# A change to a kernel

A Trainium2 kernel in raw Bass. Each change is traced through the code before it is run; then its result is given, and at the end why.

## The inputs

From the reference program:

~~~python
kernel_name = 'mk_macaron_d1_jaxref_r8_5de910'
_drawn_inputs = setup_inputs
def setup_inputs(seed: int=0):
    np.random.seed(seed)
    _w = jnp.asarray
    def _L0_attn_setup():
        import jax, jax.numpy as jnp
        import numpy as np
        BATCH, SEQ, D_MODEL, STATE_DIM = (8, 256, 128, 128)
        def _cayley_circulant_eigenvalues(a_params, n):
            half_n = n // 2
            a_full = jnp.zeros((n,), dtype=a_params.dtype)
            a_full = a_full.at[1:half_n].set(a_params[:half_n - 1])
            a_full = a_full.at[half_n + 1:].set(-a_params[:half_n - 1][::-1])
            omega = jnp.fft.fft(a_full).imag
            w2 = omega * omega
            denom = 1.0 + w2
            return ((1.0 - w2) / denom + 1j * (-2.0 * omega / denom)).astype(jnp.complex64)
        key = jax.random.key(seed)
        k1, k2, k3, k4 = jax.random.split(key, 4)
        u = jax.random.normal(k1, (BATCH, SEQ, D_MODEL), dtype=jnp.float32)
        a_params = jax.random.normal(k2, (STATE_DIM // 2,), dtype=jnp.float32) * 0.1
        B_w = jax.random.normal(k3, (STATE_DIM, D_MODEL), dtype=jnp.float32) / np.sqrt(D_MODEL).astype(np.float32)
        C_w = jax.random.normal(k4, (D_MODEL, STATE_DIM), dtype=jnp.float32) / np.sqrt(STATE_DIM).astype(np.float32)
        D = jnp.zeros((D_MODEL,), dtype=jnp.float32)
        return {'u': u, 'a_params': a_params, 'B_w': B_w, 'C_w': C_w, 'D': D}
    _L0_attn_in = _L0_attn_setup()
    def _L0_ffn_setup():
        import jax, jax.numpy as jnp
        import numpy as np
        B, S, D = (4, 256, 128)
        E = 8
        F = 512
        T = B * S
        CAP = 160
        key = jax.random.key(seed)
        k1, k2, k3, k4 = jax.random.split(key, 4)
        inputs = jax.random.normal(k1, (B, S, D), dtype=jnp.float32)
        gate_w = jax.random.normal(k2, (D, E), dtype=jnp.float32) / np.sqrt(D)
        w1 = jax.random.normal(k3, (E, D, F), dtype=jnp.float32) / np.sqrt(D)
        w2 = jax.random.normal(k4, (E, F, D), dtype=jnp.float32) / np.sqrt(F)
        return {'inputs': inputs, 'gate_w': gate_w, 'w1': w1, 'w2': w2}
    _L0_ffn_in = _L0_ffn_setup()
    _d = {'L0_attn_u': _L0_attn_in['u'], 'L0_attn_a_params': _L0_attn_in['a_params'], 'L0_attn_B_w': _L0_attn_in['B_w'], 'L0_attn_C_w': _L0_attn_in['C_w'], 'L0_attn_D': _L0_attn_in['D'], 'L0_ffn_gate_w': _L0_ffn_in['gate_w'], 'L0_ffn_w1': _L0_ffn_in['w1'], 'L0_ffn_w2': _L0_ffn_in['w2']}
    _x0 = _d['L0_attn_u']
    _d['L0_attn_u'] = jax.random.normal(jax.random.fold_in(jax.random.key(seed), 1), (8, 512, 128), dtype=_x0.dtype)
    del _x0
    return _d
def setup_inputs(seed=0):
    import zlib
    import numpy as np
    out = dict(_drawn_inputs(seed))
    spreads = {'L0_attn_D': (0.0, 0.8)}
    factors = {}
    for name, (base, spread) in spreads.items():
        noise = np.random.default_rng([zlib.crc32(name.encode()), seed]).standard_normal(out[name].shape)
        drawn = base * np.exp(spread * noise) if base else spread * noise
        out[name] = jnp.asarray(drawn.astype(out[name].dtype))
    for name, factor in factors.items():
        out[name] = (out[name] * factor).astype(out[name].dtype)
    return out
~~~

## The kernel

This version passes the check below. Parts that the changes do not touch are left out, as marked.

~~~python
import concourse.bass as bass
from concourse import mybir
from contextlib import ExitStack
def macaron_moe_ssm_kernel(nc, x_in, x_turned, a_params, b_w, c_w_turned, d_skip, gate_w, w1, w2,
                           const_center, const_early, const_late, out):
    F32, F16, BF16, I16, I32, U32 = (mybir.dt.float32, mybir.dt.float16, mybir.dt.bfloat16, mybir.dt.int16,
                                     mybir.dt.int32, mybir.dt.uint32)
    ALU, ACT, AX = mybir.AluOpType, mybir.ActivationFunctionType, mybir.AxisListType.X
    NB, SEQ, D = x_in.shape
    E, _, F = w1.shape
    P = 128
    T = NB * SEQ
    TB = SEQ // P
    NT = T // P
    CAP = 160
    SLOTS = E * CAP
    NS = SLOTS // P
    FC = F // P
    HC = FC // 2
# ... lines 20 to 29 stand in the diff
    EPS = 1e-5
    ctx = ExitStack()
    with ctx:
        def sb(name, shape, dt=F32):
# ... lines 34 to 36 left out
        banks = ctx.enter_context(nc.psum_tensor("bank", [P, 8, 512], F32))
        bank = [banks[:, i, :] for i in range(8)]
        center = sb("center", [P, P])
# ... lines 40 to 46 left out
        tri_less_one, rev, iota_place, iota_strip, token_code = part(P), part(E), part(SW), part(NSTRIP), part(NT)
# ... lines 48 to 52 left out
        token_half = sb("token_half", [P, NT], F16)
        strip_no = sb("strip_no", [P, NSTRIP, NT], I16)
        place_no = sb("place_no", [P, SW, NT], I16)
        warm_in = sb("warm_in", [P, SEQ], BF16)
        ones_bf = sb("ones_bf", [P, P], BF16)
        restart = [[sb(f"restart{n}_{k}", [P, E, (b1 - b0) * TB], BF16) for k, (b0, b1) in enumerate(PIECES[n])]
                   for n in range(2)]
        eps = sb("eps", [P, 1])
        par = sb("par", [P // 2, 1])
# ... lines 62 to 66 left out
        w1s = sb("w1s", [P, E, F])
        w2s = sb("w2s", [P, E, FC, D])
        xt = sb("xt", [P, T])
        x1 = sb("x1", [P, NT, D])
        x2 = sb("x2", [P, NT, D])
# ... lines 72 to 85 left out
        split_i = sb("split_i", [P, 2, NT], I16)
        hot_place = sb("hot_place", [P, SW, NT], F16)
        hot_strip = sb("hot_strip", [P, NSTRIP, NT], F16)
        hot_tok = sb("hot_tok", [P, NSTRIP, NT], F16)
# ... lines 90 to 111 left out
        ct = sb("ct", [P, TB + 1])
        st = sb("st", [P, TB + 1])
        c4 = sb("c4", [P, P + 1])
        s4 = sb("s4", [P, P + 1])
# ... lines 116 to 150 left out
        d_early, d_late, d_gate, d_par, d_bw, d_cw, d_dcol = (sem(f"d_{n}") for n in
                                                             ("early", "late", "gate", "par", "bw", "cw", "dcol"))
        d_w1 = [sem(f"d_w1_{i}") for i in range(2)]
        d_w2 = [sem(f"d_w2_{i}") for i in range(2)]
        d_xt = [sem(f"d_xt{b}") for b in range(NB)]
        d_x1 = [sem(f"d_x1_{b}") for b in range(NB)]
# ... lines 157 to 166 left out
        def piece(n, k):
            return n * len(PIECES[0]) + k
# ... lines 169 to 173 left out
        def rank_in(n, wd):
            return (bank[2][:, 0:wd * E], bank[2][:, P:P + wd * E])[n].rearrange("p (e t) -> p e t", e=E)
        def hot_parts(n, k):
            t0, t1 = (b * TB for b in PIECES[n][k])
            return [(t0, (t0 + t1) // 2), ((t0 + t1) // 2, t1)] if n == 0 else [(t0, t1)]
        def parts_before(n, k):
            return sum(len(hot_parts(m, j)) for m in range(2) for j in range(len(PIECES[m])) if (m, j) < (n, k))
        marked, ranked, rank_read, hot, placed, indexed = (sem(n) for n in ("marked", "ranked", "rank_read", "hot",
                                                                            "placed", "indexed"))
        w1c_ps, w1c_sb = sem("w1c_ps"), sem("w1c_sb")
        rated, slotT_ps, slotT_sb, slot_logits = (sem(n) for n in ("rated", "slotT_ps", "slotT_sb", "slot_logits"))
        gsd_r, lg_r, pe_r = (sem(n) for n in ("gsd_r", "lg_r", "pe_r"))
        h_ps, h_sb, eo_ps, eo_sb, row_ps, row_sb = (sem(n) for n in ("h_ps", "h_sb", "eo_ps", "eo_sb", "row_ps",
                                                                     "row_sb"))
        svar, ssd_r, srs_r, u_r = (sem(n) for n in ("svar", "ssd_r", "srs_r", "u_r"))
        uT_ps, uT_sb, b_ps, va_r, vb_r, j_ps, z_r = (sem(n) for n in ("uT_ps", "uT_sb", "b_ps", "va_r", "vb_r", "j_ps",
# ... lines 190 to 206 stand in the diff
            sp.dma_start(center[:, :], const_center).then_inc(d_center, 16)
            for b in range(NB):
                sp.dma_start(xt[:, b * SEQ:(b + 1) * SEQ], x_turned[:, b * SEQ:(b + 1) * SEQ]).then_inc(d_xt[b], 16)
# ... lines 210 to 220 stand in the diff
            sp.wait_ge(d_scatter, 16 * NS)
            for b in range(NB):
                sp.dma_start(x1[:, b * TB:(b + 1) * TB, :], tiles(x1_dram, b)).then_inc(d_x1[b], 16)
            for b in range(NB):
                sp.wait_ge(x2_r, b + 1)
                sp.dma_start(tiles(out_rows, b), x2[:, b * TB:(b + 1) * TB, :]).then_inc(d_out, 16)
            sp.wait_ge(d_out, 16 * NB)
            sp.wait_ge(d_scatter, 16 * NS * 2)
        @block.gpsimd
        def _(pool):
            links = [0]
            def link(ins):
                links[0] += 1
                ins.then_inc(pool_chain, 1)
                pool.wait_ge(pool_chain, links[0])
            nc.gpsimd.memset(eps[:, :], EPS).then_inc(eps_set, 1)
            for n in range(2):
                for mask in restart[n]:
                    link(nc.gpsimd.memset(mask[:, :, :], 1.0))
# ... lines 240 to 243 left out
            nc.gpsimd.tensor_copy(strip_no[:, :, :], iota_strip.unsqueeze(2).broadcast_to([P, NSTRIP, NT]))
            nc.gpsimd.tensor_copy(token_half[:, :], token_code).then_inc(pool_set, 1)
            nc.gpsimd.memset(xg[:, :, :], 0.0).then_inc(pool_set, 1)
            def gather(n):
                pool.wait_ge(indexed, n + 1)
                pool.wait_ge(pool_set, 3)
                if n == 1:
                    pool.wait_ge(d_out, 16 * NB)
# ... lines 252 to 265 left out
            gather(0)
            scatter(0)
            gather(1)
            scatter(1)
# ... lines 270 to 277 stand in the diff
            nc.scalar.copy(place_no[:, :, :], iota_place.unsqueeze(2).broadcast_to([P, SW, NT])).then_inc(place_set, 1)
            for k, (b0, b1) in enumerate(TURNED):
                rows = (b1 - b0) * Q
                act.wait_ge(lgT_ps, k + 1)
                nc.scalar.copy(lgT[0:rows, k, :], bank[2 + k][0:rows, :]).then_inc(lgT_sb, 1)
# ... lines 283 to 304 stand in the diff
                    nc.scalar.copy(xcT[:, j * P:(j + 1) * P],
                                   bank[j % 2][:, 0:P]).then_inc(slotT_sb, 1)
                def relu(e):
                    for half in range(2):
                        act.wait_ge(h_ps, n * 2 * E + 2 * e + half + 1)
                        if e >= 2:
                            act.wait_ge(eo_ps, n * E + e - 1)
                        nc.scalar.activation(hT[:, e % 2, half * HC:(half + 1) * HC, :],
                                             bank[4 + half][:, 0:HC * CAP]
                                             .rearrange("p (c s) -> p c s", c=HC), ACT.Relu).then_inc(h_sb, 1)
# ... lines 315 to 320 stand in the diff
                        nc.scalar.activation(table_load[:, 1:2], eps[:, 0:1], ACT.Exp)
                    elif kind == "e":
                        act.wait_ge(lg_r, n + 1)
                        nc.scalar.activation(pe_[:, :, :], lg[:, :, :], ACT.Exp).then_inc(pe_r, 1)
# ... lines 325 to 328 left out
            nc.scalar.copy(bkT[:, :, :], bank[0].rearrange("p (k n) -> p k n", k=TB))
            nc.scalar.copy(kall[:, 0:2 * PITCH], bank[1][:, 0:2 * PITCH])
            nc.scalar.copy(kall[:, 2 * PITCH:4 * PITCH], bank[6][:, 0:2 * PITCH])
            nc.scalar.copy(own[:, 0:PITCH], bank[1][:, 0:PITCH])
            nc.scalar.copy(own[:, PITCH:OWN], gate_c[:, 0:E]).then_inc(fin_sb, 1)
# ... lines 334 to 336 left out
            def normalise(b):
# ... lines 338 to 340 left out
                for c in range(TB):
                    ins = nc.scalar.activation(u[:, b % 2, c, :], x1[:, b * TB + c, :], ACT.Identity,
                                               scale=srs[:, b, c:c + 1])
                ins.then_inc(u_r, 1)
            def copy_uT(b):
# ... lines 346 to 348 left out
                nc.scalar.copy(uT[:, b % 2, :], bank[0]).then_inc(uT_sb, 1)
            def copy_s(b):
# ... lines 351 to 353 left out
                nc.scalar.copy(s_in[:, b % 2, :], bank[2][:, 0:P]).then_inc(s_sb, 1)
# ... lines 355 to 360 left out
            for i in range(NB):
# ... lines 362 to 366 left out
                if i + 3 < NB:
# ... lines 368 to 370 left out
        def _(dve):
            links = [0]
            def link(ins):
                links[0] += 1
                ins.then_inc(dve_chain, 1)
                dve.wait_ge(dve_chain, links[0])
# ... lines 377 to 379 left out
            link(V.memset(gate_c[:, :], 0.0))
# ... lines 381 to 383 left out
            V.tensor_scalar(above_bf[:, :], tri_less_one, -1.0, None, ALU.mult)
            V.scalar_tensor_tensor(under_bf[:, :], tri_less_one, 1.0, ident, ALU.add, ALU.subtract).then_inc(rank_set, 1)
            def eigenvalues():
# ... lines 387 to 389 left out
                link(V.tensor_tensor(om[:, 1:2], om[:, 0:1], om[:, 0:1], ALU.mult))
                link(V.tensor_scalar(om[:, 2:3], om[:, 1:2], 1.0, None, ALU.add))
                link(V.reciprocal(om[:, 3:4], om[:, 2:3]))
                link(V.tensor_scalar(om[:, 2:3], om[:, 1:2], -1.0, 1.0, ALU.mult, ALU.add))
                V.memset(ct[:, 0:1], 1.0)
                V.memset(st[:, 0:1], 0.0)
                V.tensor_tensor(ct[:, 1:2], om[:, 2:3], om[:, 3:4], ALU.mult)
                link(V.scalar_tensor_tensor(st[:, 1:2], om[:, 0:1], -2.0, om[:, 3:4], ALU.mult, ALU.mult))
            def double(c, s, first, last):
                for level in range(first, last):
                    m = 1 << level
                    V.tensor_scalar(tmp[:, 0, 0:m], s[:, 1:m + 1], s[:, m:m + 1], None, ALU.mult)
                    link(V.tensor_scalar(tmp[:, 1, 0:m], c[:, 1:m + 1], s[:, m:m + 1], None, ALU.mult))
                    V.scalar_tensor_tensor(c[:, m + 1:2 * m + 1], c[:, 1:m + 1], c[:, m:m + 1], tmp[:, 0, 0:m],
# ... lines 404 to 415 stand in the diff
                dve.wait_ge(d_dcol, 16)
                V.tensor_scalar(skip[:, 0:D], ident, dcol[:, 0:1], None, ALU.mult)
                V.tensor_scalar(skip[:, D:PITCH], gate_c[:, 0:E], dcol[:, 0:1], None, ALU.mult).then_inc(skip_set, 1)
            def turned_tables(k0, k1):
                dve.wait_ge(tables, 3)
                for k in range(k0, k1):
                    link(V.tensor_scalar(turned[:, 0:D], bq[:, :], st[:, k:k + 1], None, ALU.mult))
                    link(V.scalar_tensor_tensor(bk[:, k, :], bk[:, 0, :], ct[:, k:k + 1], turned[:, 0:D],
                                                ALU.mult, ALU.subtract))
                    link(V.tensor_scalar(turned[:, :], g2[:, :], st[:, k:k + 1], None, ALU.mult))
                    ins = V.scalar_tensor_tensor(gall[:, TB - 1 - k, :], g1, ct[:, k:k + 1], turned[:, :],
                                                 ALU.mult, ALU.subtract)
                    ins.then_inc(rows_set, 1)
                    dve.wait_ge(rows_set, k)
            def rate(logits_in, t0, wd):
                ts = slice(t0, t0 + wd)
                def by_batch(a):
                    return a.rearrange("p (b c) e -> p b c e", c=TB)
                link(V.reduce_max(top[:, ts].rearrange("p (b c) -> p b c", c=TB), logits_in, axis=AX))
                return V.tensor_tensor(by_batch(is_top[:, ts, :]), logits_in,
                                       by_batch(top[:, ts].unsqueeze(2).broadcast_to([P, wd, E])), ALU.is_equal)
            def choose(n, k, t0, wd):
                first = PIECES[n][k][0] * TB
                ts = slice(t0, t0 + wd)
                link(V.tensor_tensor(key[:, ts, :], is_top[:, ts, :],
                                     rev_bf[:, :].unsqueeze(1).broadcast_to([P, wd, E]), ALU.mult))
                link(V.reduce_max(top_key[:, ts], key[:, ts, :], axis=AX))
                return V.tensor_tensor(chosen[n][k][:, :, t0 - first:t0 - first + wd].rearrange("p e t -> p t e"),
                                       key[:, ts, :], top_key[:, ts].unsqueeze(2).broadcast_to([P, wd, E]), ALU.is_equal)
            def plain(a, wd):
                return a[:, 0:wd * E].rearrange("p (b c e) -> p b c e", c=TB, e=E)
            def mark(n, k, parts=(True, True)):
                b0, b1 = PIECES[n][k]
                if n == 0:
                    for g, (g0, g1_) in enumerate(TURNED):
                        dve.wait_ge(logits, g + 1)
                        nb = g1_ - g0
                        turned = bank[2 + g][:, 0:TB * nb * Q].rearrange("p (c b q) -> p b c q", b=nb, q=Q)
                        ins = rate(turned[:, :, :, 0:E], g0 * TB, nb * TB)
# ... lines 455 to 461 stand in the diff
                    link(choose(n, k, t0, NT - t0))
                else:
                    wd = (b1 - b0) * TB
                    if parts[0]:
                        dve.wait_ge(lg2_r, b1)
                        link(rate(logits2[:, b0 * TB:b1 * TB, :].rearrange("p (b c) e -> p b c e", c=TB), b0 * TB, wd))
                    if not parts[1]:
                        return
                    link(choose(n, k, b0 * TB, wd))
                count_up(n, k)
            def count_up(n, k):
                V.tensor_tensor_scan(counted[n][k][:, :, :].rearrange("p e t -> p (e t)"),
                                     restart[n][k][:, :, :].rearrange("p e t -> p (e t)"),
                                     chosen[n][k][:, :, :].rearrange("p e t -> p (e t)"), 0.0,
                                     ALU.mult, ALU.add).then_inc(marked, 1)
            def read_rank(n, k):
                b0, b1 = PIECES[n][k]
                dve.wait_ge(ranked, piece(n, k) + 1)
                V.tensor_tensor(own_count[:, :, b0 * TB:b1 * TB], rank_in(n, (b1 - b0) * TB), chosen[n][k][:, :, :],
                                ALU.mult).then_inc(rank_read, 1)
            def make_hot(n, k, parts=(True, True)):
                b0, b1 = PIECES[n][k]
                wd = (b1 - b0) * TB
                ts = slice(b0 * TB, b1 * TB)
                if parts[0]:
                    if n == 0:
                        dve.wait_ge(pool_set, 2)
                        dve.wait_ge(place_set, 1)
                    dve.wait_ge(rank_read, piece(n, k) + 1)
                    link(V.reduce_sum(count[:, ts], own_count[:, :, ts].rearrange("p e t -> p t e"), axis=AX))
                    V.tensor_scalar(over[:, ts], count[:, ts], CAP + 0.5, SKIP, ALU.is_gt, ALU.mult)
                    link(V.scalar_tensor_tensor(slot_f[:, ts], top_key[:, ts], -float(CAP), count[:, ts],
                                                ALU.mult, ALU.add))
                    link(V.scalar_tensor_tensor(slot_i[:, ts], slot_f[:, ts], float(SLOTS - 1), over[:, ts],
                                                ALU.add, ALU.add))
                    V.tensor_scalar(split_i[:, 0, ts], slot_i[:, ts], SW - 1, None, ALU.bitwise_and)
                    link(V.tensor_scalar(split_i[:, 1, ts], slot_i[:, ts], SW.bit_length() - 1, None,
# ... lines 499 to 512 stand in the diff
                V.tensor_scalar(unfilled[:, :], code, 0.0, SKIP / (HALF * P), ALU.is_equal, ALU.mult)
                link(V.tensor_scalar(below[:, :], code, -1.0, -1.0, ALU.mult, ALU.add))
                V.scalar_tensor_tensor(tok_low[:, :], code, -1.0, below[:, :], ALU.add, ALU.max)
                link(V.scalar_tensor_tensor(tok_high[:, :], code, 0.0, unfilled[:, :], ALU.is_lt, ALU.add))
                if n == 1:
                    dve.wait_ge(d_scatter, 16 * NS)
                for r in range(P // SW):
                    ins = V.scalar_tensor_tensor(tok[r * SW:(r + 1) * SW, :], tok_high[:, r::P // SW], float(HALF * P),
                                                 tok_low[:, r::P // SW], ALU.mult, ALU.add)
                ins.then_inc(indexed, 1)
            def slots(n):
                def slot_in(j):
                    dve.wait_ge(d_gather[j], 16 * (n + 1))
                    link(V.bn_stats(gstat[:, j, :], xg[:, j, :]))
                    V.bn_aggr(gmv[:, j, :], gstat[:, j, :]).then_inc(rated, 1)
                def half_prob():
                    dve.wait_ge(gsd_r, n + 1)
                    link(V.reciprocal(grs[:, :], gsd[:, :]))
                    dve.wait_ge(slot_logits, n + 1)
                    link(V.tensor_tensor(lg[:, :, :], bank[2][:, 0:NS * E].rearrange("p (t e) -> p t e", e=E),
                                         grs[:, :].unsqueeze(2).broadcast_to([P, NS, E]), ALU.mult))
                    link(V.reduce_max(lgx[:, :], lg[:, :, :], axis=AX))
                    V.tensor_tensor(lg[:, :, :], lg[:, :, :], lgx[:, :].unsqueeze(2).broadcast_to([P, NS, E]),
                                    ALU.subtract).then_inc(lg_r, 1)
                def half_prob_end():
                    dve.wait_ge(pe_r, n + 1)
                    link(V.reduce_sum(psm[:, :], pe_[:, :, :], axis=AX))
                    link(V.reciprocal(prc[:, :], psm[:, :]))
                    link(V.scalar_tensor_tensor(gscale[:, :], grs[:, :], 0.5, prc[:, :], ALU.mult, ALU.mult))
                for kind, i in dve_steps:
                    if kind == "i":
                        slot_in(i)
                    elif kind == "l":
                        half_prob()
                    elif kind == "d":
                        dve.wait_ge(eo_ps, n * E + i + 1)
                        V.tensor_copy(eoT[:, i * CAP:(i + 1) * CAP], bank[6 + i % 2][:, 0:CAP]).then_inc(eo_sb, 1)
                    elif kind == "t":
                        if n == 0:
                            turned_tables(i, i + 1)
                    elif kind == "f":
                        half_prob_end()
                    else:
                        dve.wait_ge(row_ps, n * NS + i + 1)
# ... lines 557 to 566 stand in the diff
            group_tables()
            skip_table()
            slots(0)
            def stats(b):
                dve.wait_ge(d_x1[b], 16)
                for c in range(TB):
                    ins = V.bn_stats(sstat[:, b, c, :], x1[:, b * TB + c, :])
                link(ins)
# ... lines 575 to 580 left out
            def turn_back(b):
# ... lines 582 to 584 left out
                V.tensor_tensor(vb[:, :], bank[1][:, 0:P], s4[:, 0:P], ALU.mult).then_inc(vb_r, 1)
                V.tensor_tensor(va[:, :], bank[1][:, 0:P], c4[:, 0:P], ALU.mult).then_inc(va_r, 1)
            def run(b):
# ... lines 588 to 593 left out
                V.tensor_tensor(zs[:, b % 2, :], z[:, 0:P], s4n[:, :], ALU.mult).then_inc(zs_r, 1)
                V.tensor_tensor(zc[:, b % 2, :], z[:, 0:P], c4[:, 0:P], ALU.mult).then_inc(zc_r, 1)
            def rate_rows(b):
                dve.wait_ge(y_ps, b + 1)
                link(V.tensor_tensor(by_half(lg_own[:, :, :]), y_out(b)[:, :, :, PITCH:OWN],
                                     by_half(ssd[:, b, :].unsqueeze(2).broadcast_to([P, TB, E])), ALU.mult))
                V.tensor_tensor(by_half(logits2[:, b * TB:(b + 1) * TB, :]), y_out(b)[:, :, :, D:PITCH],
                                by_half(lg_own[:, :, :]), ALU.add).then_inc(lg2_r, 1)
            def add_back(b):
                V.tensor_tensor(by_half(x2[:, b * TB:(b + 1) * TB, :]), y_out(b)[:, :, :, 0:D],
                                by_half(x1[:, b * TB:(b + 1) * TB, :]), ALU.add).then_inc(x2_r, 1)
# ... lines 605 to 609 left out
            for i in range(NB):
                turn_back(i)
                if i + 2 < NB:
                    invert(i + 2)
# ... lines 614 to 638 stand in the diff
            slots(1)
        @block.tensor
        def _(pe):
            M = nc.tensor.matmul
            def keep_warm(n, to=4):
                for _ in range(n):
                    M(bank[to][:, :], ones_bf[:, :], warm_in[:, :], start=True, stop=True)
            pe.wait_ge(warm_set, 1)
            keep_warm(6)
            pe.wait_ge(d_center, 16)
            pe.wait_ge(d_gate, 16)
            M(bank[5][:, 0:E], center[:, :], gate[:, :], start=True, stop=True).then_inc(gate_ps, 1)
            keep_warm(2)
            pe.wait_ge(gate_sb, 1)
            def omega():
                pe.wait_ge(d_early, 16)
                pe.wait_ge(d_par, 16)
                M(bank[5][:, E:E + 1], sines[0:P // 2, :], par[:, :], start=True, stop=True).then_inc(omega_ps, 1)
            def gate_turned(k):
                for j, b in enumerate(range(*TURNED[k])):
                    pe.wait_ge(d_xt[b], 16)
                    ins = M(bank[2 + k][j * Q:(j + 1) * Q, :], gate_c[:, :], xt[:, b * SEQ:(b + 1) * SEQ],
# ... lines 661 to 669 left out
            def gate_last():
                pe.wait_ge(d_xt[NB - 1], 16)
                for c in range(TB):
                    t = (NB - 1) * TB + c
                    ins = M(bank[1][:, c * E:(c + 1) * E], xt[:, t * P:(t + 1) * P], gate_c[:, 0:E],
                            start=True, stop=True)
                ins.then_inc(logits, 1)
            def center_w1(e0, e1):
                for e in range(e0, e1):
                    if e % (E // 2) == 0:
                        pe.wait_ge(d_w1[e // (E // 2)], 16)
# ... lines 681 to 688 stand in the diff
                pe.wait_ge(marked, piece(n, k) + 1)
                pe.wait_ge(rank_set, 1)
                if n == 1 and k >= 1:
                    pe.wait_ge(rank_read, piece(1, k - 1) + 1)
                q = rank_in(n, nb * TB)
                for before in range(k):
                    last = (PIECES[n][before][1] - PIECES[n][before][0]) * TB - 1
                    M(q, ones_bf[:, :], counted[n][before][:, :, last:last + 1].broadcast_to([P, E, nb * TB]),
                      start=(before == 0), stop=False)
                M(q, ident_bf[:, :], counted[n][k][:, :, :], start=(k == 0), stop=False)
                ends = counted[n][k][:, :, TB - 1::TB].unsqueeze(3).broadcast_to([P, E, nb, TB])
                by_batch = q.rearrange("p e (b c) -> p e b c", c=TB)
                if nb > 1:
                    M(by_batch[:, :, 1:nb, :], above_bf[:, :], ends[:, :, 0:nb - 1, :], start=False, stop=False)
                ins = M(by_batch, under_bf[:, :], ends, start=False, stop=True)
                ins.then_inc(ranked, 1)
            def place(n, k):
                for part_no, (t0, t1) in enumerate(hot_parts(n, k)):
                    pe.wait_ge(hot, parts_before(n, k) + part_no + 1)
                    for t in range(t0, t1):
                        ins = M(bank[7][0:SW, 0:NSTRIP], hot_place[:, :, t], hot_tok[:, :, t],
                                start=(t == 0), stop=(t == NT - 1))
                if k == len(PIECES[n]) - 1:
                    ins.then_inc(placed, 1)
            def slots(n):
# ... lines 714 to 725 stand in the diff
                        pe.wait_ge(slotT_sb, n * NS + i + 1)
                        pe.wait_ge(indexed, n + 1)
                        ins = M(bank[2][:, i * E:(i + 1) * E], xcT[:, i * P:(i + 1) * P], gate_c[:, 0:E],
                                start=True, stop=True)
                        if i == NS - 1:
# ... lines 731 to 736 stand in the diff
                            for c in range(HC):
                                ch = half * HC + c
                                ins = M(bank[4 + half][:, c * CAP:(c + 1) * CAP],
# ... lines 740 to 755 stand in the diff
                            pe.wait_ge(lg_r, n + 1)
                        if i >= 2:
# ... lines 758 to 767 stand in the diff
            pe.wait_ge(d_bw, 16)
            pe.wait_ge(d_cw, 16)
# ... lines 770 to 792 stand in the diff
                pe.wait_ge(rows_set, TB - 1)
                pe.wait_ge(skip_set, 1)
                for k in range(TB):
                    nc.tensor.transpose(bank[0][:, k * P:(k + 1) * P], bk[:, k, :], ident)
                for m in range(TB):
                    k_out = bank[1 + 5 * (m // 2)][:, (m % 2) * PITCH:(m % 2 + 1) * PITCH]
                    ins = M(k_out, bk[:, m, :], g1, start=True, stop=(m > 0))
                    if m == 0:
                        M(k_out, center[:, :], skip[:, :], start=False, stop=True)
# ... lines 802 to 811 left out
            def group_sum(b):
# ... lines 813 to 815 left out
                for c in range(TB):
                    ins = M(bank[1][:, 0:P], bkT[:, TB - 1 - c, :], uT_of(b, c), start=(c == 0), stop=(c == TB - 1))
                ins.then_inc(b_ps, 1)
            def own_rows(b):
                if b >= 2:
                    pe.wait_ge(x2_r, b - 1)
                for c in range(TB):
                    M(y_out(b)[:, c // 2, c % 2, :], uT_of(b, c), own[:, :], start=(c % 2 == 0), stop=False)
            def turn_sum(b):
                pe.wait_ge(vb_r, b + 1)
                pe.wait_ge(va_r, b + 1)
                M(bank[1][:, P:2 * P], turn, vb[:, :], start=True, stop=True).then_inc(j_ps, 1)
            def cross_rows(b):
# ... lines 829 to 831 left out
                M(y[:, 0, 1, 0:PITCH], uT_of(b, 0), lags(1, 1)[:, 0, :], start=False, stop=False)
                M(y[:, 1, :, 0:PITCH], uT_of(b, 0), lags(2, 3), start=False, stop=False)
                M(y[:, 1, :, 0:PITCH], uT_of(b, 1), lags(1, 2), start=False, stop=False)
                M(y[:, 1, 1, 0:PITCH], uT_of(b, 2), lags(1, 1)[:, 0, :], start=False, stop=False)
            def state_in(b):
                pe.wait_ge(zs_r, b + 1)
# ... lines 838 to 845 stand in the diff
                pe.wait_ge(s_sb, b + 1)
                y = y_out(b)
                M(y[:, 0, :, 0:PITCH], s_in[:, b % 2, :], gall[:, 0:2, :], start=False, stop=True)
                M(y[:, 1, :, 0:PITCH], s_in[:, b % 2, :], gall[:, 2:4, :], start=False, stop=True).then_inc(y_ps, 1)
            lag_tables()
            keep_warm(20)
            pe.wait_ge(fin_sb, 1)
            pe.wait_ge(d_x1[0], 16)
            keep_warm(15)
            turn_u(0)
            keep_warm(2)
            for i in range(NB):
# ... lines 858 to 865 stand in the diff
                turn_sum(i)
                cross_rows(i)
# ... lines 868 to 879 stand in the diff
    eye = np.eye(P)
    k = np.arange(P) % (P // 2)
    rows = np.arange(1, P + 1)
    sines = -2.0 * np.sin(2 * np.pi * ((rows[:, None] * k[None, :]) % P) / P)
# ... lines 884 to 887 left out
    early = np.concatenate([
        eye, sines,
        (n[:, None] <= n[None, :]).astype(float) - 1.0,
        np.tile(E - np.arange(E), (P, 1)), np.tile(np.arange(SW), (P, 1)), np.tile(np.arange(NSTRIP), (P, 1)),
# ... lines 892 to 906 left out
def kernel(**inputs):
# ... lines 908 to 910 left out
    ins = {n: np.ascontiguousarray(inputs[n]) for n in (
        "L0_attn_u", "L0_attn_a_params", "L0_attn_B_w", "L0_attn_C_w", "L0_attn_D", "L0_ffn_gate_w", "L0_ffn_w1", "L0_ffn_w2")}
# ... lines 913 to 915 left out
    center, early, late = shape_constants(np, 128, n_experts, 64, n_experts * 160 // 64, shape[0] * shape[1] // 128)
# ... lines 917 to 928 left out
~~~

## The check

Each version is built for the chip and then run in the instruction-level simulator with its race detector on. The run must end, and the outputs must be finite and agree with the reference within bounds. A version can fail by a data race, a semaphore race, a deadlock, NaN or inf, wrong values, a read of memory that it has not written, or a refusal by the build. The simulator fills memory that was never written with NaN and refuses most reads of bytes that still belong to an earlier tile.

## Change 1, to the kernel above

~~~diff
--- before.py
+++ after.py
@@ -20,10 +20,9 @@
     Q = 32
     SW = 64
     NSTRIP = SLOTS // SW
-    PIECES = [[(0, NB)], [(0, 4), (4, NB - 1), (NB - 1, NB)]]
+    PIECES = [[(0, NB)], [(0, 3), (3, 6), (6, NB)]]
     TURNED = [(0, 4), (4, NB - 1)]
     HALF = NT // 2
-    ROUTE_FROM = PIECES[1][0][1]
     PITCH = D + E
     OWN = PITCH + E
     SKIP = 2.0 * T
@@ -190,17 +189,19 @@
                                                                       "z_r"))
         zc_r, zs_r, s_ps, s_sb, y_ps, lg2_r, x2_r = (sem(n) for n in ("zc_r", "zs_r", "s_ps", "s_sb", "y_ps", "lg2_r",
                                                                       "x2_r"))
+        def w1c_bank(e):
+            return 5 * (e % 2) if e < E // 2 else 3
         def experts_before(j):
             return -(-(j + 1) * P // CAP)
         def tiles_before(e):
             return -(-(e + 1) * CAP // P)
         def steps(text):
             return [(word[0], int(word[1])) for word in text.split()]
-        pe_steps = steps("i0 x1 i1 x2 u0 i2 d0 i3 u1 i4 l0 l1 u2 i5 d1 i6 i7 l2 l3 l4 l5 i8 i9 l6 l7 l8 l9 "
-                         "u3 d2 o0 o1 u4 o2 d3 o3 u5 o4 d4 u6 o5 d5 u7 d6 o6 d7 o7 o8 o9")
+        pe_steps = steps("i0 x1 i1 c4 u0 i2 c5 d0 i3 u1 c6 i4 l0 l1 u2 i5 d1 c7 i6 i7 l2 l3 l4 l5 i8 i9 l6 l7 l8 l9 "
+                         "u3 d2 o0 o1 u4 o2 d3 u5 o3 o4 d4 u6 o5 d5 u7 o6 d6 a7 o7 b7 o8 o9")
         dve_steps = steps("i0 i1 i2 d0 t1 i3 i4 i5 i6 d1 i7 i8 i9 l0 f0 d2 o0 o1 o2 d3 t2 "
-                          "o3 d4 o4 t3 o5 d5 d6 o6 d7 o7 o8 o9")
-        act_steps = steps("i0 i1 u0 i2 i3 u1 i4 u2 i5 i6 i7 i8 i9 g0 e0 u3 u4 u5 u6 u7")
+                          "o3 o4 d4 t3 o5 d5 o6 d6 o7 d7 o8 o9")
+        act_steps = steps("i0 i1 c4 u0 i2 c5 i3 u1 c6 i4 u2 i5 c7 i6 i7 i8 i9 g0 e0 u3 u4 u5 u6 u7")
         block = ctx.enter_context(nc.Block())
         @block.sync
         def _(sp):
@@ -210,11 +211,11 @@
             sp.dma_start(bw[:, :], b_w).then_inc(d_bw, 16)
             sp.dma_start(cwT[:, :], c_w_turned).then_inc(d_cw, 16)
             sp.dma_start(cl[:, :], const_late).then_inc(d_late, 16)
-            for i in range(2):
-                h = slice(i * E // 2, (i + 1) * E // 2)
+            halves = [slice(i * E // 2, (i + 1) * E // 2) for i in range(2)]
+            for i, h in enumerate(halves):
                 sp.dma_start(w1s[:, h, :], w1[h].rearrange("e d f -> d e f")).then_inc(d_w1[i], 16)
-                for e in range(i * E // 2, (i + 1) * E // 2):
-                    sp.dma_start(w2s[:, e, :, :], w2[e].rearrange("(c p) d -> p c d", p=P)).then_inc(d_w2[i], 16)
+            for e in range(E):
+                sp.dma_start(w2s[:, e, :, :], w2[e].rearrange("(c p) d -> p c d", p=P)).then_inc(d_w2[2 * e // E], 16)
             sp.dma_start(dcol[:, :], d_skip.rearrange("(n o) -> n o", o=1)).then_inc(d_dcol, 16)
             sp.dma_start(x1_dram, x_rows).then_inc(d_fill, 16)
             sp.wait_ge(d_fill, 16)
@@ -270,8 +271,8 @@
         @block.scalar
         def _(act):
             act.dma_start(gate[:, :], gate_w).then_inc(d_gate, 16)
+            act.dma_start(par[:, :], a_params.rearrange("(n o) -> n o", o=1)).then_inc(d_par, 16)
             act.dma_start(ce[:, :], const_early).then_inc(d_early, 16)
-            act.dma_start(par[:, :], a_params.rearrange("(n o) -> n o", o=1)).then_inc(d_par, 16)
             act.wait_ge(eps_set, 1)
             nc.scalar.activation(table_load[:, 0:1], eps[:, 0:1], ACT.Sqrt)
             act.wait_ge(d_early, 16)
@@ -283,22 +284,21 @@
             def centered(e0, e1):
                 for e in range(e0, e1):
                     act.wait_ge(w1c_ps, e + 1)
-                    nc.scalar.copy(w1s[:, e, :], bank[5 * (e % 2)][:, :]).then_inc(w1c_sb, 1)
+                    nc.scalar.copy(w1s[:, e, :], bank[w1c_bank(e)][:, :]).then_inc(w1c_sb, 1)
             act.wait_ge(set_ps, 1)
             nc.scalar.copy(g1[:, 0:D], bank[4][:, 0:P])
             nc.scalar.copy(g2[:, 0:D], bank[4][:, P:2 * P])
             nc.scalar.copy(bwT[:, :], bank[6][:, 0:P]).then_inc(tables, 1)
-            centered(0, 2)
+            centered(0, 1)
             act.wait_ge(set_ps, 2)
             nc.scalar.copy(gT[:, :], bank[4][:, 0:2 * P])
             nc.scalar.copy(bwc[:, :], bank[6][:, P:2 * P]).then_inc(tables, 1)
-            centered(2, 4)
+            centered(1, 4)
             act.wait_ge(set_ps, 3)
             nc.scalar.copy(g1[:, D:PITCH], bank[4][:, 0:E])
             nc.scalar.copy(g2[:, D:PITCH], bank[4][:, E:2 * E])
             nc.scalar.copy(bk[:, 0, :], bank[6][:, 0:D])
             nc.scalar.copy(bq[:, :], bank[6][:, D:2 * D]).then_inc(tables, 1)
-            centered(4, E)
             def slots(n):
                 def slot_in(j):
                     act.wait_ge(slotT_ps, n * NS + j + 1)
@@ -315,6 +315,9 @@
                 for kind, i in act_steps:
                     if kind == "i":
                         slot_in(i)
+                    elif kind == "c":
+                        if n == 0:
+                            centered(i, i + 1)
                     elif kind == "g":
                         act.wait_ge(rated, n * NS + NS)
                         nc.scalar.activation(gsd[:, :], gmv[:, :, 1], ACT.Sqrt, bias=eps[:, 0:1]).then_inc(gsd_r, 1)
@@ -404,12 +407,14 @@
                                            ALU.mult, ALU.subtract)
                     link(V.scalar_tensor_tensor(s[:, m + 1:2 * m + 1], s[:, 1:m + 1], c[:, m:m + 1],
                                                 tmp[:, 1, 0:m], ALU.mult, ALU.add))
-            def group_tables():
+            def group_first():
                 V.memset(c4[:, 0:1], 1.0)
                 V.memset(s4[:, 0:1], 0.0)
                 V.tensor_copy(c4[:, 1:2], ct[:, TB:TB + 1])
                 link(V.tensor_copy(s4[:, 1:2], st[:, TB:TB + 1]))
-                double(c4, s4, 0, 7)
+                double(c4, s4, 0, 1)
+            def group_tables():
+                double(c4, s4, 1, 7)
                 V.tensor_scalar(s4n[:, :], s4[:, 0:P], -1.0, None, ALU.mult)
                 V.memset(z[:, 0:1], 0.0)
             def skip_table():
@@ -455,7 +460,6 @@
                         if g == 0:
                             link(ins)
                             choose(n, k, g0 * TB, nb * TB)
-                            double(ct, st, 0, 1)
                     dve.wait_ge(logits, len(TURNED) + 1)
                     link(rate(plain(bank[1], TB), (NB - 1) * TB, TB))
                     t0 = TURNED[-1][0] * TB
@@ -499,14 +503,16 @@
                                          ALU.logical_shift_right))
                 if not parts[1]:
                     return
-                link(V.tensor_tensor(hot_strip[:, :, ts], split_i[:, 1, ts].unsqueeze(1).broadcast_to([P, NSTRIP, wd]),
-                                     strip_no[:, :, ts], ALU.is_equal))
-                V.tensor_tensor(hot_tok[:, :, ts], hot_strip[:, :, ts],
-                                token_half[:, ts].unsqueeze(1).broadcast_to([P, NSTRIP, wd]), ALU.mult)
                 for t0, t1 in hot_parts(n, k):
-                    V.tensor_tensor(hot_place[:, :, t0:t1],
-                                    split_i[:, 0, t0:t1].unsqueeze(1).broadcast_to([P, SW, t1 - t0]),
-                                    place_no[:, :, t0:t1], ALU.is_equal).then_inc(hot, 1)
+                    V.tensor_tensor(hot_strip[:, :, t0:t1],
+                                    split_i[:, 1, t0:t1].unsqueeze(1).broadcast_to([P, NSTRIP, t1 - t0]),
+                                    strip_no[:, :, t0:t1], ALU.is_equal)
+                    link(V.tensor_tensor(hot_place[:, :, t0:t1],
+                                         split_i[:, 0, t0:t1].unsqueeze(1).broadcast_to([P, SW, t1 - t0]),
+                                         place_no[:, :, t0:t1], ALU.is_equal))
+                    V.tensor_tensor(hot_tok[:, :, t0:t1], hot_strip[:, :, t0:t1],
+                                    token_half[:, t0:t1].unsqueeze(1).broadcast_to([P, NSTRIP, t1 - t0]),
+                                    ALU.mult).then_inc(hot, 1)
             def index(n):
                 code = bank[7][0:SW, 0:NSTRIP]
                 dve.wait_ge(placed, n + 1)
@@ -557,10 +563,11 @@
                         V.scalar_tensor_tensor(xnew[:, i, :], bank[2 + i % 2][:, 0:P],
                                                gscale[:, i:i + 1], xg[:, i, :], ALU.mult, ALU.add).then_inc(row_sb, 1)
             eigenvalues()
+            double(ct, st, 0, 2)
+            group_first()
             dve.wait_ge(pool_set, 1)
             for k in range(len(PIECES[0])):
                 mark(0, k)
-                double(ct, st, 1, 2)
                 read_rank(0, k)
                 make_hot(0, k)
             index(0)
@@ -614,25 +621,26 @@
                 if i >= 1:
                     rate_rows(i - 1)
                     add_back(i - 1)
-                if i == ROUTE_FROM + 2:
+                if i == 5:
                     read_rank(1, 0)
+                if i == 7:
+                    read_rank(1, 1)
                 run(i)
                 if i + 3 < NB:
                     stats(i + 3)
-                if i == ROUTE_FROM:
+                if i == 3:
                     mark(1, 0, (True, False))
-                if i == ROUTE_FROM + 1:
+                if i == 4:
                     mark(1, 0, (False, True))
-                if i == ROUTE_FROM + 2:
-                    make_hot(1, 0, (True, False))
-                if i == ROUTE_FROM + 3:
-                    make_hot(1, 0, (False, True))
-            mark(1, 1)
+                if i == 5:
+                    make_hot(1, 0)
+                if i == 6:
+                    mark(1, 1)
+                if i == 7:
+                    make_hot(1, 1)
             rate_rows(NB - 1)
             mark(1, 2)
             add_back(NB - 1)
-            read_rank(1, 1)
-            make_hot(1, 1)
             read_rank(1, 2)
             make_hot(1, 2)
             index(1)
@@ -681,8 +689,8 @@
                     if e == 1:
                         pe.wait_ge(omega_sb, 1)
                     if e >= 2:
-                        pe.wait_ge(w1c_sb, e - 1)
-                    M(bank[5 * (e % 2)][:, :], center[:, :], w1s[:, e, :], start=True, stop=True).then_inc(w1c_ps, 1)
+                        pe.wait_ge(w1c_sb, e - 1 if e < E // 2 else e)
+                    M(bank[w1c_bank(e)][:, :], center[:, :], w1s[:, e, :], start=True, stop=True).then_inc(w1c_ps, 1)
             def rank(n, k):
                 b0, b1 = PIECES[n][k]
                 nb = b1 - b0
@@ -714,12 +722,15 @@
                 for kind, i in pe_steps:
                     if kind == "x":
                         keep_warm(i)
+                    elif kind == "c":
+                        if n == 0:
+                            center_w1(i, i + 1)
                     elif kind == "i":
                         pe.wait_ge(d_gather[i], 16 * (n + 1))
                         if i >= 2:
                             pe.wait_ge(slotT_sb, n * NS + i - 1)
                         elif n == 0:
-                            pe.wait_ge(w1c_sb, E)
+                            pe.wait_ge(w1c_sb, E // 2)
                         nc.tensor.transpose(bank[i % 2][:, 0:P], xg[:, i, :], ident)\
                             .then_inc(slotT_ps, 1)
                     elif kind == "l":
@@ -731,6 +742,8 @@
                             ins.then_inc(slot_logits, 1)
                     elif kind == "u":
                         pe.wait_ge(slotT_sb, n * NS + tiles_before(i))
+                        if n == 0:
+                            pe.wait_ge(w1c_sb, max(E // 2, i + 1))
                         for half in range(2):
                             if i >= 1:
                                 pe.wait_ge(h_sb, n * 2 * E + 2 * (i - 1) + half + 1)
@@ -740,16 +753,18 @@
                                         w1s[:, i, ch * P:(ch + 1) * P], xcT[:, i * CAP:(i + 1) * CAP],
                                         start=True, stop=True)
                             ins.then_inc(h_ps, 1)
-                    elif kind == "d":
-                        if n == 0 and i % (E // 2) == 0:
-                            pe.wait_ge(d_w2[i // (E // 2)], 16 * (E // 2))
-                        pe.wait_ge(h_sb, n * 2 * E + 2 * i + 2)
-                        if i >= 2:
-                            pe.wait_ge(eo_sb, n * E + i - 1)
-                        for c in range(FC):
+                    elif kind in "dab":
+                        if kind != "b":
+                            if n == 0 and i % (E // 2) == 0:
+                                pe.wait_ge(d_w2[i // (E // 2)], 16 * (E // 2))
+                            pe.wait_ge(h_sb, n * 2 * E + 2 * i + 2)
+                            if i >= 2:
+                                pe.wait_ge(eo_sb, n * E + i - 1)
+                        for c in {"d": range(FC), "a": range(HC), "b": range(HC, FC)}[kind]:
                             ins = M(bank[6 + i % 2][:, 0:CAP], w2s[:, i, c, :], hT[:, i % 2, c, :],
                                     start=(c == 0), stop=(c == FC - 1))
-                        ins.then_inc(eo_ps, 1)
+                        if kind != "a":
+                            ins.then_inc(eo_ps, 1)
                     else:
                         pe.wait_ge(eo_sb, n * E + min(E, experts_before(i)))
                         if i == 0:
@@ -758,10 +773,11 @@
                             pe.wait_ge(row_sb, n * NS + i - 1)
                         nc.tensor.transpose(bank[2 + i % 2][:, 0:P], eoT[:, i * P:(i + 1) * P], ident)\
                             .then_inc(row_ps, 1)
+            omega()
             gate_turned(0)
-            omega()
             turn_logits(0)
             gate_turned(1)
+            keep_warm(2)
             turn_logits(1)
             gate_last()
             pe.wait_ge(d_late, 16)
@@ -770,23 +786,23 @@
             nc.tensor.transpose(bank[6][:, 0:P], bw[:, :], ident)
             M(bank[4][:, 0:P], basis_out, cwT[:, :], start=True, stop=True)
             M(bank[4][:, P:2 * P], basis_turned, cwT[:, :], start=True, stop=True).then_inc(set_ps, 1)
-            center_w1(0, 2)
+            keep_warm(4, 0)
+            center_w1(0, 1)
             pe.wait_ge(pool_set, 1)
             rank(0, 0)
             pe.wait_ge(tables, 1)
             M(bank[6][:, P:2 * P], bwT[:, :], center[:, :], start=True, stop=True)
             nc.tensor.transpose(bank[4][:, 0:P], g1[:, 0:D], ident)
             nc.tensor.transpose(bank[4][:, P:2 * P], g2[:, 0:D], ident).then_inc(set_ps, 1)
-            center_w1(2, 4)
+            center_w1(1, 4)
             place(0, 0)
             pe.wait_ge(tables, 2)
             M(bank[6][:, 0:D], basis_in[:, 0:P], bwc[:, :], start=True, stop=True)
             M(bank[6][:, D:2 * D], basis_in[:, P:2 * P], bwc[:, :], start=True, stop=True)
             M(bank[4][:, 0:E], gT[:, 0:P], gate_c[:, 0:E], start=True, stop=True)
             M(bank[4][:, E:2 * E], gT[:, P:2 * P], gate_c[:, 0:E], start=True, stop=True).then_inc(set_ps, 1)
-            center_w1(4, E)
             pe.wait_ge(tables, 3)
-            keep_warm(2)
+            keep_warm(4)
             slots(0)
             def lag_tables():
                 pe.wait_ge(row_sb, NS)
@@ -838,8 +854,8 @@
                 pe.wait_ge(zc_r, b + 1)
                 if b >= 1:
                     pe.wait_ge(s_sb, b)
-                if b == ROUTE_FROM + 2:
-                    pe.wait_ge(rank_read, piece(1, 0) + 1)
+                if b in (5, 7):
+                    pe.wait_ge(rank_read, piece(1, (b - 5) // 2) + 1)
                 M(bank[2][:, 0:P], turn, zs[:, b % 2, :], start=True, stop=False)
                 M(bank[2][:, 0:P], ident, zc[:, b % 2, :], start=False, stop=True).then_inc(s_ps, 1)
             def state_rows(b):
@@ -858,8 +874,8 @@
                 group_sum(i)
                 if i >= 1:
                     state_rows(i - 1)
-                if i == ROUTE_FROM + 2:
-                    rank(1, 0)
+                if i in (5, 7):
+                    rank(1, (i - 5) // 2)
                 own_rows(i)
                 if i + 1 < NB:
                     turn_u(i + 1)
@@ -868,12 +884,11 @@
                 state_in(i)
             state_rows(NB - 1)
             place(1, 0)
-            rank(1, 1)
             rank(1, 2)
-            keep_warm(4, 6)
             place(1, 1)
+            keep_warm(2, 0)
             place(1, 2)
-            keep_warm(16, 6)
+            keep_warm(9, 0)
             slots(1)
 def shape_constants(np, P, E, SW, NSTRIP, NT):
     n = np.arange(P)
~~~

### Trace

1. The diff, in order.
   - `PIECES[1]` becomes (0,3),(3,6),(6,8); `ROUTE_FROM` goes.
   - `w1c_bank`: experts 0-3 use banks 0/5, experts 4-7 use bank 3. Step lists gain c4-c7 and a7/b7 and are reordered.
   - sync: both w1 halves load before w2. scalar: `par` DMA before `early`.
   - ACT: `centered` ranges (0,1), (1,4), rest inside `slots(0)`.
   - DVE: `double(ct, st, 0, 2)` and `group_first` early; `make_hot` regrouped by part; loop-time routing moved.
   - PE: `center_w1` split, new waits in "i" and "u", split down-projection, `omega` first, warm matmuls in banks 4 and 0, `rank(1,1)` inside the loop.

2. Shapes: NB=8, SEQ=512, TB=4, NT=32, E=8, NS=10. Rank widths for n=1 are 12, 12, 8 tiles. `rank_in(1, 12)` is columns 128:224 of bank 2, 96 wide, inside the bank. `restart` is sized from `PIECES`. The allocations of `chosen` and `counted` are left out; the printed uses index them by piece. `last` is 11 for both earlier pieces, matching 12 columns. `ends` for nb=3 is [P,8,3,4], and for nb=2 the `above_bf` matmul covers one batch. Arithmetic holds.

3. Do the doublings read finished data? `eigenvalues` ends with a link on `st[:, 1:2]`, issued after `ct[:, 1:2]`. Level 0 writes column 2, level 1 columns 3:5, each level ending in a link on s, so `ct[:, TB:TB+1]` exists for `group_first`. That copies into column 1 of c4/s4, links, and doubles level 0 into column 2. `group_tables` then does levels 1-6, the last (m=64) writing 65:129 of 129 columns. All columns are covered exactly once. The ScalarE/VectorE queues are strict FIFO per the Trainium skill's PSUM page, and each consumer follows a wait on a later-issued link.

4. Is omega safe first? The PE has passed `gate_sb`, so bank 5's gate result has been read. It waits `d_early` and `d_par`, whose DMAs ACT issues before any wait. `center_w1` e=1 still waits `omega_sb` before overwriting bank 5. No circle.

5. Early centering. `keep_warm(4, 0)` writes bank 0 just before `center_w1(0, 1)` writes it from the same queue; no reader there yet in printed lines. PE: e=0, `rank(0,0)`, tables 1, set 2, e=1 (bank 5), e=2 waits `w1c_sb`>=1, e=3 waits 2. ACT: set 1, expert 0, set 2, experts 1-3, set 3. e=3's wait needs expert 1's copy, which ACT reaches because set 2 was issued before e=1. It proceeds, and set 3 follows `place(0,0)`.

6. Bank 3 for experts 4-7. Earlier users are the turned logits, read by DVE in `mark(0,0)`. c4 follows i0, which waits `d_gather[0]`; that gather waits `indexed`, issued by DVE after those reads. e=4 waits `w1c_sb`>=4, e=5 waits 5, e=7 waits 7: one buffer, each prior copy finished. The next writer of bank 3 is o1. It follows o0's `lg_r` wait; `lg_r` follows `gsd_r`, which ACT raises in g0 after c7. So the last copy precedes o1.

7. `w1s` reads: "u" waits `w1c_sb` >= `max(E // 2, i + 1)`; u0 waits 4, freeing bank 5, u4 waits 5, u7 waits 8. i0 and i1 wait 4, freeing bank 0. `keep_warm(4)` on bank 4 follows tables 3, after ACT's reads. ACT's own overwrite of `w1s` follows `w1c_ps`.

8. Could the interleaved lists lock? First trips: c5 needs ACT c4, after i0 and i1; d0 needs ACT u0; u1 needs slotT_sb 3 (ACT i2); c6 needs ACT c5. Middle: u2 needs slotT_sb 4 and h_sb 4, ACT i3 then u1; i5 needs 4; c7 needs ACT c6; i6 needs slotT_sb 5 (i4), i7 needs 6 (i5, after u2, whose d0 wait is met). ACT c7 precedes i6 on ACT as on PE.
   Tail: o3 needs eo_sb 4 (DVE d3, after o2); o5 needs 5 (DVE d4, after o3 o4); o6 needs 6 (d5 after o5); d6 needs relu(6), which needs eo_ps 5; a7 needs h_sb 16 and relu(7) needs eo_ps 6, from d5. o7 needs eo_sb 7 (DVE d6 after o6); b7 completes, DVE does o7 then d7; o8 needs eo_sb 8. Every wait points backward.

9. Split expert 7: a7 runs c=0,1 with start on c=0; b7 runs c=2,3 and increments `eo_ps` once. Between them o7 transposes into bank 3. Per the Trainium skill's PSUM page a start flag clears only its own bank, so bank 7's partial sum survives. b7 repeats no waits, and needs none after a7's on the same queue.

10. `make_hot`: `split_i` is linked in the first part. Per range, `hot_strip` precedes a linked `hot_place`, so `hot_tok` reads finished strips; its `hot` increment comes last of the three. Counts stay 2 for n=0 and 1 per piece for n=1, as `parts_before` expects. Earlier PE reads of these tables end before `placed`, which `index(0)` awaits.

11. Loop routing on DVE. i=3: `lg2_r`>=3, met by `rate_rows(2)` just before. i=4 marks piece 0 (`marked`=2). i=5: PE `rank(1,0)` awaits 2 and DVE awaits `ranked` 2. i=6: `lg2_r`>=6 met by `rate_rows(5)`; `marked`=3. i=7: PE `rank(1,1)` awaits `marked` 3 and `rank_read` 2, both past. Then tail piece 2 awaits `lg2_r` 8, after `state_rows(7)`. No lock.

12. Bank 2 conflict? Before each in-loop rank, `state_rows(i-1)` awaits `s_sb`, so ACT has read the previous state. After it, `state_in(5)` awaits `rank_read` 2 and `state_in(7)` awaits 3, so DVE's rank read is finished. `rank(1,2)` follows `state_rows(7)` and awaits `rank_read` 3. Is the left-out part of `turn_u` on bank 2? `copy_uT` reads bank 0, which indicates otherwise.

13. Tail warm matmuls use bank 0, whose last reader is `copy_uT(7)`. The wait in `group_sum` is among left-out lines, but its matmuls consume that copied `uT`. x1 of `slots(1)` in bank 4 follows i0's gather, which awaits all `d_out`, hence all `y_out` reads. `place(1,0)` to `place(1,2)` accumulate in bank 7 without another writer.

14. DMA order changes only timing: `2 * e // E` sends four w2 loads to each semaphore, and 64 is still awaited. Weighing: nothing found fails. The riskiest new access is bank 3 shared between late centering and o1, closed by the `lg_r` wait reached through `gsd_r`; next is bank 2 at i=7, closed by `b in (5, 7)`. Remaining doubt lies in left-out loop lines. The forecast is a pass.

Verdict before the run: it passes the check (chance of passing: 88 in 100).

### Result

The version passed the check. It also gave the right result on a Trainium2 chip.

## Why change 1 passed

A near version failed with a data race:

~~~text
PsumBankConflict: PSUM bank conflict (core 0): PE WRITE(bank) and the earlier DVE READ(bank) both use PSUM bank 6, partitions 0-31, and nothing orders them: the earlier instruction is DVE instruction #322 and engine PE is only synchronized with DVE instructions through #321.
Prior Instruction I-1122 : DVE TensorTensor out=[dt.float32@x2_set+3584:[[4096, 128], [1, 512]]] in=[dt.float32@bank_set+2560:[[4096, 128], [512, 2], [144, 2], [1, 128]], dt.float32@x1_set+3584:[[4096, 128], [1, 512]]] op=AluOpType.add  update:S[x2_r]++1
[cut]
~~~

From that version to this one:

~~~diff
--- before.py
+++ after.py
@@ -887,7 +887,7 @@
             rank(1, 2)
             place(1, 1)
-            keep_warm(2, 6)
+            keep_warm(2, 0)
             place(1, 2)
-            keep_warm(9, 6)
+            keep_warm(9, 0)
             slots(1)
 def shape_constants(np, P, E, SW, NSTRIP, NT):
~~~

The easiest place to break was the PE tail: `rank(1, 2)`, `place(1, 1)`, `keep_warm(2, 0)`. In the earlier kernel `read_rank(1, 1)` followed `add_back(NB - 1)` on DVE, and `rank(1, 2)` waited for its `rank_read`. That wait also ordered PE after the last `x2_r` add, so warm matmuls into bank 6 were safe.

The change moves `read_rank(1, 1)` and `make_hot(1, 1)` into the loop at i=7, before that add. PE's newest wait on DVE is then likely `marked` from `mark(1, 2)`, the call just before the add.

The near version kept `keep_warm(2, 6)`. The message names a PE write against DVE #322, the add with `update:S[x2_r]++1` that reads two banks from offset 2560 (banks 5 and 6), with PE synchronized only through #321, likely `count_up`'s scan. Writing bank 0 avoids those banks. Its last printed reader is `copy_uT(7)`, and later matmuls need that copy; the wait itself is left out. `place(1, 2)` waits for `make_hot(1, 2)`, after the add, so the second call was likely ordered even in bank 6.

The rule, that two engines on one PSUM bank and quadrant must be ordered, is in the message and the Trainium skill's PSUM page.

The trace in hindsight. Step 13 decided it: it placed the tail warm matmuls in bank 0 and followed that bank's last reader. It did not notice that moving `read_rank(1, 1)` removed the wait covering bank 6, and step 14 ranked bank 3 and bank 2 as riskiest instead. Recounted: `w1c_sb` thresholds 4 to 7, `experts_before` 4, 4, 5, 6, 7, 8 for o3 to o8, and `rank_read` 2 and 3 all agree with the code. Step 12 guessed at `turn_u`, and step 13 rested on the left-out wait in `group_sum` and the unprinted `y_out`. The simulator pass settles those doubts for the checker; the chip run gave the right result.

To carry over. When a wait's producer is moved earlier on its engine, list the accesses it used to cover by queue order, and check that every filler matmul behind that wait writes a PSUM bank whose last reader is still ordered before it.
